# A change to a kernel

A Trainium2 kernel in raw Bass. Each change is traced through the code before it is run; then its result is given, and at the end why.

## The inputs

From the reference program:

~~~python
kernel_name = 'mk_vit_tower_postln_d1_tok_img768_r4_eac02f'
~~~

The reference program's inputs, by name, type and shape:

~~~text
x: float32 [16, 96, 96, 3]
L0_tok_W: float32 [768, 192]
L0_tok_b: float32 [192]
L0_attn_w_qkv: float32 [2304, 192]
L0_attn_w_out: float32 [192, 768]
L0_attn_b_out: float32 [192]
L0_attn_scale: float32 [12]
L0_ffn_Wr: float32 [192, 8]
L0_ffn_br: float32 [8]
L0_ffn_Wgu: float32 [8, 192, 384]
L0_ffn_bgu: float32 [8, 384]
L0_ffn_Wd: float32 [8, 192, 192]
L0_ffn_bd: float32 [8, 192]
~~~

## The kernel

This version passes the check below. Parts that the changes do not touch are left out, as marked.

~~~python
import math
import concourse.bass as bass
from concourse import mybir
from contextlib import ExitStack
D = 192
DA, DB = 128, 64
PD, NC = 768, 6
B, SEQ = 16, 36
T = B * SEQ
TH = T // 2
H, DH = 12, 64
NP = H // 2
E, FI = 8, 192
NPAIR = E // 2
NT = 3 * NPAIR
IMG = 3
GRP = IMG * SEQ
SIZES = [GRP] * (B // IMG) + [SEQ * (B % IMG)] * (B % IMG > 0)
OFFS = [GRP * g for g in range(len(SIZES))]
NG = len(SIZES)
NU = 2 * NG
BANK = 512
HB = 3
LN_EPS, NORM_EPS = 1e-5, 1e-8
ALPHA, LIMIT = 1.702, 7.0
MASKED = -2.0 ** 126
C_TOKB, C_BOUT, C_SCALE, C_BR, C_BGU, C_IOTA, C_WR, C_BD = 0, 2, 4, 10, 18, 42, 50, 66
C_SMALL = C_BD + D
TD = 96
LAST_LO = 2 * NT - 3
NACT = 6
XW = T + 2 * 128
STG = 6
STGW = 768
def vit_layer(nc, xw_in, w_qkv_a, w_qkv_b, w_out, w_gu_a, w_gu_b, w_down, small, out):
    f32, f32r, bf16, u32 = mybir.dt.float32, mybir.dt.float32r, mybir.dt.bfloat16, mybir.dt.uint32
    ALU = mybir.AluOpType
    ACT = mybir.ActivationFunctionType
    X = mybir.AxisListType.X
    ctx = ExitStack()
    with ctx:
        def sb(name, shape, dt=f32):
            return ctx.enter_context(nc.sbuf_tensor(name, shape, dt))
        def sem(name):
            return ctx.enter_context(nc.semaphore(name))
        def f(ap):
            return ap.bitcast(f32)
# ... lines 48 to 58 left out
        V = reg_x[:, 0:NG * PD].rearrange("p (g n) -> p g n", g=NG)
# ... lines 60 to 65 left out
        res = reg_q[:, 4032:5184].rearrange("p (j n) -> p j n", j=6)
        zs = reg_q[:, 5184:5760].rearrange("p (j n) -> p j n", j=3)
# ... lines 68 to 71 left out
        PT = reg_p[:, 12 * GRP:24 * GRP].rearrange("p (k n) -> p k n", k=2)
# ... lines 73 to 81 left out
        h1 = sb("h1", [128, 2, D])
        w2T = sb("w2T", [40, T], f32r)
        zstats = sb("zstats", [128, 3, 6])
        zmv = sb("zmv", [128, 2, 3, 2])
        zvar = sb("zvar", [128, 2, 3])
        zrstd = sb("zrstd", [128, 2, 3])
        ident = sb("ident", [128, 128])
        fold = sb("fold", [128, 128])
        minus_r = sb("minus_r", [128, 128], f32r)
        ident_r = sb("ident_r", [128, 128], f32r)
        onehot = sb("onehot", [40, E * 128], f32r)
        small_hi = sb("small_hi", [128, 16 + D], f32r)
        small_lo = sb("small_lo", [128, 16 + D], f32r)
# ... lines 95 to 118 left out
        ps = ctx.enter_context(nc.psum_tensor("ps", [128, 8, BANK], f32))
        def halves(bank):
            return ps[:, bank:bank + 2, 0:TH]
        def two(ap):
            return ap.rearrange("p (a n) -> p a n", a=2)
# ... lines 124 to 126 left out
        (s_filler, s_fill, s_sel, s_const, s_smprep, s_smhi, s_xhi, s_xlo, s_whi, s_wlod, s_wlop, s_tok, s_hthi, s_htlo, s_hb,
         s_qk, s_sq, s_raw, s_ssq, s_ssk, s_fold, s_ln1, s_root, s_ln2, s_r, s_v, s_vev, s_qn, s_kn0, s_kn,
         s_s, s_mx, s_sub, s_e, s_sum, s_rinv, s_p, s_pt, s_ptev, s_pv, s_oev, s_op,
         s_st, s_mv, s_ve, s_rstd, s_h1, s_ht, s_h1hi, s_h1lo, s_lgm, s_lg, s_top, s_gap, s_ti, s_idx, s_egap,
         s_rs, s_p1, s_sel0, s_sel1, s_w2, s_wt, s_w2hi, s_w2lo,
         s_gm, s_um, s_bm, s_g, s_glu, s_u, s_b, s_act, s_ahi, s_alo, s_alod, s_dn, s_z, s_zd, s_zt, s_zs,
         s_zst, s_zmv, s_zve, s_zrstd, s_res) = [
            sem(n) for n in (
                "s_filler s_fill s_sel s_const s_smprep s_smhi s_xhi s_xlo s_whi s_wlod s_wlop s_tok s_hthi s_htlo s_hb "
                "s_qk s_sq s_raw s_ssq s_ssk s_fold s_ln1 s_root s_ln2 s_r s_v s_vev s_qn s_kn0 s_kn "
                "s_s s_mx s_sub s_e s_sum s_rinv s_p s_pt s_ptev s_pv s_oev s_op "
                "s_st s_mv s_ve s_rstd s_h1 s_ht s_h1hi s_h1lo s_lgm s_lg s_top s_gap s_ti s_idx s_egap "
                "s_rs s_p1 s_sel0 s_sel1 s_w2 s_wt s_w2hi s_w2lo "
                "s_gm s_um s_bm s_g s_glu s_u s_b s_act s_ahi s_alo s_alod s_dn s_z s_zd s_zt s_zs "
                "s_zst s_zmv s_zve s_zrstd s_res").split()]
        pieces = []
        for s in range(3):
            pieces.append([(w_qkv_a[s], 0, 128)])
            pieces.append([(w_qkv_b[s], 0, 64), (w_qkv_b[s], 64, 128)])
        P_GU = [(6, 7), (8, 9), (11, 12), (14, 15)]
        P_WD = [10, 13, 16]
# ... lines 148 to 152 left out
        def raw_piece(k):
            return stage[:, k % STG, :]
        def arrival(k):
            return s_piece[k], 16 * len(pieces[k])
        def gu_place(s):
            return (s + 3) % NPAIR
        def piece_dst(k):
            if k < 6:
                return wqkv[:, k // 2, k % 2]
            s = [i for i in range(NPAIR) if k in P_GU[i]][0]
            return wgu[:, gu_place(s), P_GU[s].index(k)]
        def lo_done(k):
            return (s_wlod, k + 1) if k < 2 else (s_wlop, w_count(k))
        def w_count(k):
            return k - 1 + sum(1 for i in P_WD if i <= k)
        uses = [("qk", m) for m in range(10)] + [("sum", 0), ("qk", 10), ("qk", 11), ("v", 0), ("v", 1), ("sum", 1)]
        uses += [("v", g) for g in range(2, NG)]
        slot = {use: 2 * (n % 4) for n, use in enumerate(uses)}
        def slot_read(use):
            n = uses.index(use)
            if n < 4:
                return None
            kind, j = uses[n - 4]
            return {"qk": s_raw, "sum": s_ln1, "v": s_vev}[kind], j + 1
        def s_bank(u):
            return 2 * (u % 2)
        O_BANK, W_COL = 6, HB * GRP
        L_BANK, HT_COL, LG_COL = 7, D, D + 2 * GRP
        ACC = 6
        def place(n):
            return n if n < Z0_AT else n + 1
        Z0_AT = NT + 4
        def e_bank(n):
            return 3 * (place(n) % 2)
        def z_bank(a):
            return 3 * ((Z0_AT if a == 0 else 2 * NT + 1) % 2)
        block = ctx.enter_context(nc.Block())
        @block.sync
        def _(sp):
            for c in range(NC):
                sp.dma_start(xs[:, c], xw_in[c]).then_inc(s_x[c], 16)
                if c == 0:
                    sp.dma_start(sm[:, :], small).then_inc(s_small, 16)
            for k in range(len(pieces)):
                if k >= STG:
                    sp.wait_ge(*lo_done(k - STG))
                for src, p0, p1 in pieces[k]:
                    sp.dma_start(raw_piece(k)[p0:p1, :], src).then_inc(s_piece[k], 16)
                if k == 5:
                    sp.dma_start(wout[:, :, :], w_out).then_inc(s_wo, 16)
            for j in range(6):
                sp.wait_ge(s_res, j + 1)
                sp.dma_start(out[TD * j:TD * j + TD, :], res[0:TD, j, :]).then_inc(s_out, 16)
            sp.wait_ge(s_out, 16 * 6)
        @block.gpsimd
        def _(pool):
# ... lines 209 to 213 left out
            def fill(ap, base, pattern, value, n):
                pool.wait_ge(s_sel, n)
                nc.gpsimd.affine_select(out=ap, in_=ap, compare_op=ALU.not_equal, fill=value, base=base,
                                        pattern=pattern, channel_multiplier=1).then_inc(s_sel, 1)
# ... lines 218 to 227 left out
            def w_lo(k):
                pool.wait_ge(*arrival(k))
                pool.wait_ge(s_whi, k + 1)
                raw = raw_piece(k)
                if k in P_WD:
                    c = 4 * P_WD.index(k)
                    raw = raw.rearrange("p (c n) -> p c n", c=4)
                    nc.gpsimd.tensor_tensor(wd[:, c:c + 4, 256:384], raw[:, :, 0:DA], f(wd[:, c:c + 4, 0:DA]),
                                            ALU.subtract).then_inc(s_wlop, 1)
                    nc.gpsimd.tensor_tensor(wd[:, c:c + 4, 192:256], raw[:, :, DA:D], f(wd[:, c:c + 4, 128:192]),
                                            ALU.subtract).then_inc(s_wlop, 1)
                else:
                    dst = piece_dst(k)
                    if k >= 8:
                        pool.wait_ge(s_v, NG)
                    nc.gpsimd.tensor_tensor(dst[:, 1, :], raw, f(dst[:, 0, :]), ALU.subtract).then_inc(s_wlop, 1)
            def add_square(m):
                pool.wait_ge(s_sq, m + 1)
                if m > 7:
                    pool.wait_ge(s_ssk, m - 7)
                nc.gpsimd.tensor_tensor(ss[:, 1], ss[:, 1], sq[:, m % 3], ALU.add).then_inc(s_ssk, 1)
# ... lines 249 to 252 left out
            def k_norm(g):
                n, o = SIZES[g], OFFS[g]
                kk = qk[:, NP:2 * NP, o:o + n]
                if g == 1:
                    pool.wait_ge(s_r, 2)
                    pool.wait_ge(s_raw, 12)
                nc.gpsimd.tensor_tensor(kk, kk, rnorm[:, 1:2, o:o + n].to_broadcast([128, NP, n]),
                                        ALU.mult).then_inc(s_kn, 1)
            def probs(u):
                n = SIZES[u // 2]
                pool.wait_ge(s_rinv, u + 1)
                pp = Pr[0:n, u % 2, 0:6 * n].rearrange("p (h j) -> p h j", h=6)
                nc.gpsimd.tensor_tensor(pp, pp, rinv[0:n, u % 2, :].unsqueeze(2).to_broadcast([n, 6, n]),
                                        ALU.mult).then_inc(s_p, 1)
            def root(g, n, ve, done):
                pool.wait_ge(ve, g + 1)
                nc.gpsimd.tensor_tensor(rstd[0:n, :], var_e[0:n, :], half[0:n, :], ALU.pow).then_inc(done, 1)
            def gap_exp(g):
                n = SIZES[g]
                pool.wait_ge(s_gap, g + 1)
                nc.gpsimd.tensor_tensor(rt[0:n, 3:4], euler[0:n, :], rt[0:n, 2:3], ALU.pow).then_inc(s_egap, 1)
            def z_root(a):
                pool.wait_ge(s_zve, a + 1)
                nc.gpsimd.tensor_tensor(zrstd[0:TD, a, :], zvar[0:TD, a, :], half[0:TD, :].to_broadcast([TD, 3]),
                                        ALU.pow).then_inc(s_zrstd, 1)
            def act_lo(n):
                pool.wait_ge(s_ahi, n + 1)
                nc.gpsimd.tensor_tensor(acts[:, n % NACT, 1], act_f[:, n % 4], f(acts[:, n % NACT, 0]),
                                        ALU.subtract).then_inc(s_alo, 1)
# ... lines 282 to 296 left out
            gap_exp(4)
            act_lo(0)
            root(5, SIZES[5], s_ve, s_rstd)
            act_lo(1)
            w_lo(14)
            gap_exp(5)
            act_lo(2)
            w_lo(15)
            act_lo(3)
            w_lo(16)
            for n in range(4, 2 * NT - 3):
                act_lo(n)
                if n == NT + 6:
                    z_root(0)
            z_root(1)
        @block.scalar
        def _(act):
            def x_hi(c):
                act.wait_ge(s_x[c], 16)
                nc.scalar.activation(xw[:, c, 0, :], xs[:, c, :], ACT.Copy).then_inc(s_xhi, 1)
            def w_hi(k):
                act.wait_ge(*arrival(k))
                raw = raw_piece(k)
                if k in P_WD:
                    c = 4 * P_WD.index(k)
                    dst = wd[:, c:c + 4, 0:D]
                    raw = raw.rearrange("p (c n) -> p c n", c=4)
                else:
                    dst = piece_dst(k)[:, 0, :]
                    if k >= 8:
                        act.wait_ge(s_v, NG)
                nc.scalar.activation(dst, raw, ACT.Copy).then_inc(s_whi, 1)
            x_hi(0)
# ... lines 330 to 335 left out
            for t in range(2):
                act.wait_ge(s_tok, 2 * NC - 1 + t)
                nc.scalar.activation(two(hT[:, t]), halves(4 + 2 * t), ACT.Identity,
                                     bias=sm[:, C_TOKB + t:C_TOKB + t + 1]).then_inc(s_hthi, 1)
            def h_bias(t):
                act.wait_ge(s_htlo, t + 1)
                act.wait_ge(s_smprep, 4)
                nc.scalar.activation(two(hb[:, t]), halves(4 + 2 * t), ACT.Identity,
                                     bias=tbo[:, t:t + 1]).then_inc(s_hb, 1)
            h_bias(0)
            h_bias(1)
            def square(m):
                act.wait_ge(s_qk, m + 1)
                if 4 <= m % NP:
                    act.wait_ge(s_ssk if m >= NP else s_ssq, m % NP - 3)
                elif m > NP:
                    act.wait_ge(s_ssq, 5)
                dst = ss[:, m // NP] if m % NP == 0 else sq[:, m % 3]
                nc.scalar.activation(two(dst), halves(slot["qk", m]), ACT.Square).then_inc(s_sq, 1)
            def norm(t):
                act.wait_ge(s_fold, t + 1)
                nc.scalar.activation(two(rnorm[:, t]), halves(slot["sum", t]), ACT.Ln, bias=tiny[:, :]).then_inc(s_ln1, 1)
                act.wait_ge(s_ln1, t + 1)
                nc.scalar.activation(rnorm[:, t], rnorm[:, t], ACT.Exp, scale=0.5).then_inc(s_root, 1)
                act.wait_ge(s_root, t + 1)
                nc.scalar.activation(rnorm[:, t], rnorm[:, t], ACT.Ln, bias=small_eps[:, :]).then_inc(s_ln2, 1)
                act.wait_ge(s_ln2, t + 1)
                nc.scalar.activation(rnorm[:, t], rnorm[:, t], ACT.Exp, scale=-0.5).then_inc(s_r, 1)
            def v_evac(g):
                n = SIZES[g]
                act.wait_ge(s_v, g + 1)
                nc.scalar.activation(V[0:n, g].rearrange("p (a n) -> p a n", a=2),
                                     ps[0:n, slot["v", g]:slot["v", g] + 2, 0:PD // 2], ACT.Copy).then_inc(s_vev, 1)
            w_hi(2)
            for m in range(10):
                square(m)
                if m in (0, 1, 2, 3, 4):
                    w_hi(m + 3)
            act.wait_ge(s_const, 1)
            square(10)
            square(11)
            norm(0)
            v_evac(0)
            v_evac(1)
            norm(1)
            for g in range(2, NG):
                v_evac(g)
            def exps(u):
                n = SIZES[u // 2]
                act.wait_ge(s_sub, u + 1)
                if u >= 2:
                    act.wait_ge(s_pt, u - 1)
                b = s_bank(u)
                nc.scalar.activation(Pr[0:n, u % 2, 0:6 * n].rearrange("p (b n) -> p b n", b=2),
                                     ps[0:n, b:b + 2, 0:HB * n], ACT.Exp).then_inc(s_e, 1)
            def pt_evac(u):
                n = SIZES[u // 2]
                act.wait_ge(s_pt, u + 1)
                if u >= 2:
                    act.wait_ge(s_pv, u - 1)
                nc.scalar.activation(PT[0:n, u % 2, 0:6 * n].rearrange("p (b n) -> p b n", b=2),
                                     ps[0:n, 4:6, 0:HB * n], ACT.Copy).then_inc(s_ptev, 1)
            def o_evac(u):
# ... lines 399 to 403 left out
                nc.scalar.activation(oT[:, g % 2, 3 * j:3 * j + 3, 0:n],
                                     ps[:, O_BANK, 0:HB * n].rearrange("p (m n) -> p m n", m=3), ACT.Copy)\
                    .then_inc(s_oev, 1)
            def h1_evac(g):
                n, o = SIZES[g], OFFS[g]
                act.wait_ge(s_ht, g + 1)
                nc.scalar.activation(h1T[:, 0:2, o:o + n],
                                     ps[:, L_BANK, HT_COL:HT_COL + 2 * n].rearrange("p (k n) -> p k n", k=2),
                                     ACT.Copy).then_inc(s_h1hi, 1)
            def w2_hi(g):
                n, o = SIZES[g], OFFS[g]
                act.wait_ge(s_wt, g + 1)
                nc.scalar.activation(w2T[:, o:o + n], ps[0:40, O_BANK, W_COL:W_COL + n], ACT.Copy).then_inc(s_w2hi, 1)
            def expert(n):
                act.wait_ge(s_g, n + 1)
                nc.scalar.activation(glu[:, n % 4], glu[:, n % 4], ACT.Gelu_apprx_sigmoid).then_inc(s_glu, 1)
            def act_hi(n):
                act.wait_ge(s_act, n + 1)
                if n >= NACT:
                    act.wait_ge(s_dn, n - NACT + 1)
                nc.scalar.activation(acts[:, n % NACT, 0], act_f[:, n % 4], ACT.Copy).then_inc(s_ahi, 1)
            def z_copy(a):
                act.wait_ge(s_dn, NT * (a + 1))
                if a == 1:
                    act.wait_ge(s_zt, 1)
                nc.scalar.activation(zT[:, 0], ps[:, ACC, 0:TH], ACT.Copy).then_inc(s_z, 1)
            def z_evac():
                act.wait_ge(s_zt, 1)
                nc.scalar.activation(zs[0:TD, 0:2, :], ps[0:TD, z_bank(0), 0:2 * D].rearrange("p (i n) -> p i n", i=2),
                                     ACT.Copy).then_inc(s_zs, 1)
                nc.scalar.activation(zs[0:TD, 2, :], ps[0:TD, z_bank(0) + 1, 0:D], ACT.Copy).then_inc(s_zs, 1)
            for k in range(0, NU):
                if k < NU:
# ... lines 437 to 448 left out
            pt_evac(11)
            h1_evac(4)
            w2_hi(3)
            expert(0)
            o_evac(11)
            w_hi(14)
            expert(1)
            act_hi(0)
            w_hi(15)
            w2_hi(4)
            expert(2)
            act_hi(1)
            w_hi(16)
            h1_evac(5)
            expert(3)
            act_hi(2)
            expert(4)
            act_hi(3)
            w2_hi(5)
            expert(5)
            act_hi(4)
            expert(6)
            act_hi(5)
            for n in range(7, 2 * NT):
                expert(n)
                act_hi(n - 1)
                if n == NT + 3:
                    z_copy(0)
                if n == NT + 4:
                    z_evac()
            act_hi(2 * NT - 1)
            z_copy(1)
        @block.vector
        def _(dve):
            def x_lo(c):
                dve.wait_ge(s_x[c], 16)
                dve.wait_ge(s_xhi, c + 1)
                nc.vector.tensor_tensor(xw[:, c, 1, :], xs[:, c, :], f(xw[:, c, 0, :]), ALU.subtract).then_inc(s_xlo, 1)
            def w_lo(k):
                dve.wait_ge(*arrival(k))
                dve.wait_ge(s_whi, k + 1)
                dst = piece_dst(k)
                nc.vector.tensor_tensor(dst[:, 1, :], raw_piece(k), f(dst[:, 0, :]), ALU.subtract).then_inc(s_wlod, 1)
# ... lines 492 to 521 left out
            def raw(m):
                dve.wait_ge(s_sq, m + 1)
                if m < NP:
                    nc.vector.tensor_scalar(two(qk[:, m]), halves(slot["qk", m]), inv_scale[:, m:m + 1], None,
                                            ALU.mult).then_inc(s_raw, 1)
                else:
                    nc.vector.tensor_copy(two(qk[:, m]), halves(slot["qk", m])).then_inc(s_raw, 1)
            def add_square(m):
                if m > 1:
                    dve.wait_ge(s_ssq, m - 1)
                nc.vector.tensor_tensor(ss[:, 0], ss[:, 0], sq[:, m % 3], ALU.add).then_inc(s_ssq, 1)
            def q_norm(g):
                n, o = SIZES[g], OFFS[g]
                qq = qk[:, 0:NP, o:o + n]
                if g == 0:
                    dve.wait_ge(s_r, 1)
                    dve.wait_ge(s_raw, NP)
                nc.vector.tensor_tensor(qq, qq, rnorm[:, 0:1, o:o + n].to_broadcast([128, NP, n]),
                                        ALU.mult).then_inc(s_qn, 1)
            def first_k():
                kk = qk[:, NP:2 * NP, 0:GRP]
                dve.wait_ge(s_r, 2)
                dve.wait_ge(s_raw, 12)
                nc.vector.tensor_tensor(kk, kk, rnorm[:, 1:2, 0:GRP].to_broadcast([128, NP, GRP]),
                                        ALU.mult).then_inc(s_kn0, 1)
            dve.wait_ge(s_smprep, 4)
            raw(0)
            for m in range(1, 12):
                raw(m)
                if m < NP:
                    add_square(m)
            q_norm(0)
            q_norm(1)
            first_k()
            def row_max(u):
                n = SIZES[u // 2]
                dve.wait_ge(s_s, u + 1)
                if u >= 2:
                    dve.wait_ge(s_sub, u - 1)
                b = s_bank(u)
                nc.vector.reduce_max(mx_r[0:n, u % 2, :].rearrange("p (b h) -> p b h", b=2),
                                     ps[0:n, b:b + 2, 0:HB * n].rearrange("p b (h j) -> p b h j", h=HB),
                                     X).then_inc(s_mx, 1)
# ... lines 565 to 573 left out
            def statistics(g, src, st_done, mv_done, ve_done):
                n = src.shape[0]
                nc.vector.bn_stats(stats[0:n, :], src).then_inc(st_done, 1)
                dve.wait_ge(st_done, g + 1)
                nc.vector.bn_aggr(mv[0:n, :], stats[0:n, :]).then_inc(mv_done, 1)
                dve.wait_ge(mv_done, g + 1)
                nc.vector.tensor_scalar_add(var_e[0:n, :], mv[0:n, 1:2], LN_EPS).then_inc(ve_done, 1)
            def ln1_stats(g):
                n = SIZES[g]
                dve.wait_ge(s_op, g + 1)
                if g >= 1:
                    dve.wait_ge(s_h1, g)
                statistics(g, ps[0:n, L_BANK, 0:D], s_st, s_mv, s_ve)
            def ln1(g):
                n = SIZES[g]
                dve.wait_ge(s_rstd, g + 1)
                if g >= 2:
                    dve.wait_ge(s_ht, g - 1)
                nc.vector.tensor_scalar(h1[0:n, g % 2, 0:D], ps[0:n, L_BANK, 0:D], mv[0:n, 0:1], rstd[0:n, 0:1],
                                        ALU.subtract, ALU.mult).then_inc(s_h1, 1)
            def h1_lo(g):
                n, o = SIZES[g], OFFS[g]
                dve.wait_ge(s_h1hi, g + 1)
                nc.vector.tensor_tensor(h1T[:, 2, o:o + n], ps[:, L_BANK, HT_COL:HT_COL + n], f(h1T[:, 0, o:o + n]),
                                        ALU.subtract).then_inc(s_h1lo, 1)
                nc.vector.tensor_tensor(h1T[up, 1, o:o + n], ps[up, L_BANK, HT_COL + n:HT_COL + 2 * n],
                                        f(h1T[up, 1, o:o + n]), ALU.subtract).then_inc(s_h1lo, 1)
            def router_top(g):
                n = SIZES[g]
                dve.wait_ge(s_lgm, g + 1)
                nc.vector.tensor_tensor(lg[0:n, :], ps[0:n, L_BANK, LG_COL:LG_COL + 8], sm[0:n, C_BR:C_BR + 8],
                                        ALU.add).then_inc(s_lg, 1)
                dve.wait_ge(s_lg, g + 1)
                nc.vector.max(top[0:n, :], lg[0:n, :]).then_inc(s_top, 1)
                dve.wait_ge(s_top, g + 1)
                nc.vector.tensor_tensor(rt[0:n, 2:3], top[0:n, 1:2], top[0:n, 0:1], ALU.subtract).then_inc(s_gap, 1)
                nc.vector.max_index(top_i[0:n, :], top[0:n, :], lg[0:n, :]).then_inc(s_ti, 1)
                dve.wait_ge(s_ti, g + 1)
                nc.vector.tensor_copy(rt[0:n, 0:2], top_i[0:n, 0:2]).then_inc(s_idx, 1)
            def router_weights(g):
                n = SIZES[g]
                iota = sm[0:n, C_IOTA:C_IOTA + 8]
                dve.wait_ge(s_egap, g + 1)
                nc.vector.tensor_scalar_add(rt[0:n, 6:7], rt[0:n, 3:4], 1.0).then_inc(s_rs, 1)
                dve.wait_ge(s_idx, g + 1)
                nc.vector.tensor_scalar(sel[0:n, 0], iota, rt[0:n, 1:2], rt[0:n, 3:4], ALU.is_equal,
                                        ALU.mult).then_inc(s_sel0, 1)
                dve.wait_ge(s_rs, g + 1)
                nc.vector.reciprocal(rt[0:n, 4:5], rt[0:n, 6:7]).then_inc(s_p1, 1)
                dve.wait_ge(s_sel0, g + 1)
                nc.vector.scalar_tensor_tensor(out=sel[0:n, 1], in0=iota, scalar=rt[0:n, 0:1], in1=sel[0:n, 0],
                                               op0=ALU.is_equal, op1=ALU.add).then_inc(s_sel1, 1)
                dve.wait_ge(s_sel1, g + 1)
                dve.wait_ge(s_p1, g + 1)
                if g >= 1:
                    dve.wait_ge(s_wt, g)
                nc.vector.tensor_scalar(w2[0:n, :].rearrange("p (a e) -> p a e", a=2)[:, :, 0:8],
                                        sel[0:n, 1:2, :].to_broadcast([n, 2, 8]), rt[0:n, 4:5], None,
                                        ALU.mult).then_inc(s_w2, 1)
            def w2_lo(g):
                n, o = SIZES[g], OFFS[g]
                dve.wait_ge(s_w2hi, g + 1)
                nc.vector.tensor_tensor(w2T[32:40, o:o + n], ps[32:40, O_BANK, W_COL:W_COL + n],
                                        f(w2T[32:40, o:o + n]), ALU.subtract).then_inc(s_w2lo, 1)
            def expert_in(n):
                c = n % NT
                s, k = divmod(c, 3)
                cg = C_BGU + 6 * s + k
                b = e_bank(n)
                dve.wait_ge(s_gm, n + 1)
                if n >= 4:
                    dve.wait_ge(s_act, n - 3)
                nc.vector.tensor_scalar(glu[:, n % 4], ps[:, b, 0:TH], sm[:, cg:cg + 1], LIMIT,
                                        ALU.add, ALU.min).then_inc(s_g, 1)
                dve.wait_ge(s_um, n + 1)
                nc.vector.tensor_scalar(upw[:, n % 4], ps[:, b + 1, 0:TH], bup1[:, c:c + 1], LIMIT + 1,
                                        ALU.add, ALU.min).then_inc(s_u, 1)
                if n >= 1:
                    expert_act(n - 1)
                dve.wait_ge(s_bm, n + 1)
                dve.wait_ge(s_u, n + 1)
                nc.vector.scalar_tensor_tensor(out=upw[:, n % 4], in0=upw[:, n % 4], scalar=1.0 - LIMIT,
                                               in1=ps[:, b + 2, 0:TH], op0=ALU.max, op1=ALU.mult).then_inc(s_b, 1)
            def expert_act(n):
                dve.wait_ge(s_glu, n + 1)
                dve.wait_ge(s_b, n + 1)
                if n >= 4:
                    dve.wait_ge(s_alo, min(n - 3, LAST_LO))
                nc.vector.tensor_tensor(act_f[:, n % 4], upw[:, n % 4], glu[:, n % 4], ALU.mult).then_inc(s_act, 1)
            def act_lo(n):
                dve.wait_ge(s_ahi, n + 1)
                nc.vector.tensor_tensor(acts[:, n % NACT, 1], act_f[:, n % 4], f(acts[:, n % NACT, 0]),
                                        ALU.subtract).then_inc(s_alod, 1)
            def z_tail(a):
                dve.wait_ge(s_dn, NT * (a + 1))
                if a == 1:
                    dve.wait_ge(s_zt, 1)
                nc.vector.tensor_copy(zT[:, 1], ps[:, ACC + 1, 0:TH]).then_inc(s_zd, 1)
            def z_tile(a, i):
                if a == 0:
                    return zs[0:TD, i, :]
                return ps[0:TD, z_bank(1) + i // 2, D * (i % 2):D * (i % 2) + D]
            def ln2_stats(a):
                if a == 0:
                    dve.wait_ge(s_zs, 2)
                else:
                    dve.wait_ge(s_zt, 2)
                for i in range(3):
                    nc.vector.bn_stats(zstats[0:TD, i, :], z_tile(a, i)).then_inc(s_zst, 1)
                for i in range(3):
                    dve.wait_ge(s_zst, 3 * a + i + 1)
                    nc.vector.bn_aggr(zmv[0:TD, a, i, :], zstats[0:TD, i, :]).then_inc(s_zmv, 1)
                dve.wait_ge(s_zmv, 3 * a + 3)
                nc.vector.tensor_scalar_add(zvar[0:TD, a, :], zmv[0:TD, a, :, 1], LN_EPS).then_inc(s_zve, 1)
            def ln2_scale(a):
                dve.wait_ge(s_zrstd, a + 1)
                for i in range(3):
                    nc.vector.tensor_scalar(res[0:TD, 3 * a + i, :], z_tile(a, i), zmv[0:TD, a, i, 0:1],
                                            zrstd[0:TD, a, i:i + 1], ALU.subtract, ALU.mult).then_inc(s_res, 1)
            row_max(0)
            for k in range(0, NU):
                if k >= 4 and k % 2 == 0 and k // 2 - 2 < NG:
                    ln1_stats(k // 2 - 2)
                if k >= 7 and k % 2 == 1 and k // 2 - 3 < NG:
                    w2_lo(k // 2 - 3)
                if k + 1 < NU:
                    row_max(k + 1)
                if k >= 5 and k % 2 == 1 and k // 2 - 2 < NG:
                    router_top(k // 2 - 2)
                if k >= 4 and k % 2 == 0 and k // 2 - 2 < NG:
                    ln1(k // 2 - 2)
                if k < NU:
                    sum_recip(k)
                if k >= 4 and k % 2 == 0 and k // 2 - 2 < NG:
                    h1_lo(k // 2 - 2)
                if k >= 5 and k % 2 == 1 and k // 2 - 2 < NG:
                    router_weights(k // 2 - 2)
                if k % 2 == 0 and 2 + k // 2 < NG:
                    q_norm(2 + k // 2)
            ln1_stats(4)
            ln1(4)
            expert_in(0)
            h1_lo(4)
            w2_lo(3)
            expert_in(1)
            router_top(4)
            expert_in(2)
            router_weights(4)
            ln1_stats(5)
            expert_in(3)
            ln1(5)
            w2_lo(4)
            expert_in(4)
            h1_lo(5)
            router_top(5)
            expert_in(5)
            router_weights(5)
            expert_in(6)
            w2_lo(5)
            for n in range(7, 2 * NT):
                expert_in(n)
                if n == 2 * NT - 1:
                    act_lo(2 * NT - 3)
                if n == NT + 3:
                    z_tail(0)
                if n == NT + 6:
                    ln2_stats(0)
                if n == NT + 7:
                    ln2_scale(0)
            expert_act(2 * NT - 1)
            act_lo(2 * NT - 2)
            act_lo(2 * NT - 1)
            z_tail(1)
            ln2_stats(1)
            ln2_scale(1)
        @block.tensor
        def _(pe):
            mm = nc.tensor.matmul
            def keep_warm(n):
                for _ in range(n):
                    mm(ps[:, 3, :], filler[:, 0:128], filler[:, :], start=True, stop=True)
# ... lines 755 to 768 left out
            def wide(bank, w_a, w_b, x, a):
                cols = slice(TH * a, TH * a + TH)
                out_ap = ps[:, bank, 0:TH]
                mm(out_ap, w_a(0), x[:, 0, cols], start=True, stop=False)
                mm(out_ap, w_a(1), x[:, 0, cols], start=False, stop=False)
                mm(out_ap, w_a(0), x[:, 2, cols], start=False, stop=False)
                mm(out_ap, w_b(0), x[:, 1, cols], start=False, stop=False)
                return mm(out_ap, w_b(1), x[:, 1, cols], start=False, stop=True)
# ... lines 777 to 808 left out
            def norm_sum(t):
                pe.wait_ge(s_sel, 7)
                pe.wait_ge(s_ssk if t else s_ssq, 5)
                pe.wait_ge(*slot_read(("sum", t)))
                for a in range(2):
                    last = mm(ps[:, slot["sum", t] + a, 0:TH], fold[:, :], ss[:, t, TH * a:TH * a + TH],
                              start=True, stop=True)
                last.then_inc(s_fold, 1)
            def v_proj(g):
                n, o = SIZES[g], OFFS[g]
                if g == 0:
                    pe.wait_ge(*lo_done(5))
                pe.wait_ge(*slot_read(("v", g)))
                tok = slice(o, o + n)
                for a in range(2):
                    cols = slice(PD // 2 * a, PD // 2 * (a + 1))
                    out_ap = ps[0:n, slot["v", g] + a, 0:PD // 2]
                    mm(out_ap, hT[:, 0, tok], wqkv[:, 2, 0, 0, cols], start=True, stop=False)
                    mm(out_ap, hT[:, 0, tok], wqkv[:, 2, 0, 1, cols], start=False, stop=False)
                    mm(out_ap, hT[:, 2, tok], wqkv[:, 2, 0, 0, cols], start=False, stop=False)
                    mm(out_ap, hT[:, 1, tok], wqkv[:, 2, 1, 0, cols], start=False, stop=False)
                    last = mm(out_ap, hT[:, 1, tok], wqkv[:, 2, 1, 1, cols], start=False, stop=True)
                last.then_inc(s_v, 1)
            keep_warm(2)
            first_qk()
            for m in range(1, 10):
                qk_unit(m)
            norm_sum(0)
            qk_unit(10)
            qk_unit(11)
            v_proj(0)
            v_proj(1)
            norm_sum(1)
            for g in range(2, NG):
                v_proj(g)
            def scores(u):
                g, j = divmod(u, 2)
                n, o = SIZES[g], OFFS[g]
                b = s_bank(u)
                if u == 0:
                    pe.wait_ge(s_const, 1)
                if u < 2:
                    pe.wait_ge(s_vev, u + 3)
                else:
                    pe.wait_ge(s_e, u - 1)
                for i in range(2):
                    mm(ps[0:n, b + i, 0:HB * n], mask_l[:, 0:n],
                       mask_r[:, :].rearrange("p (h j) -> p h j", h=HB)[:, :, 0:n], start=True, stop=False,
                       skip_group_check=True)
                pe.wait_ge(s_qn, g + 1)
                if g == 0:
                    pe.wait_ge(s_kn0, 1)
                else:
                    pe.wait_ge(s_kn, g)
                for m in range(3):
                    for i in range(2):
                        r = slice(64 * i, 64 * i + 64)
                        last = mm(ps[0:n, b + i, m * n:(m + 1) * n], qk[r, 3 * j + m, o:o + n],
                                  qk[r, NP + 3 * j + m, o:o + n], start=False, stop=False, skip_group_check=True)
                last.then_inc(s_s, 1)
            def subtract_max(u):
                n = SIZES[u // 2]
                b = s_bank(u)
                pe.wait_ge(s_mx, u + 1)
                for i in range(2):
                    last = mm(ps[0:n, b + i, 0:HB * n], minus_r[0:n, 0:n],
                              mx_r[0:n, u % 2, HB * i:HB * i + HB].unsqueeze(2).to_broadcast([n, HB, n]),
                              start=False, stop=True, skip_group_check=True)
                last.then_inc(s_sub, 1)
            def p_transpose(u):
                n = SIZES[u // 2]
                if u == 0:
                    pe.wait_ge(s_vev, NG - 1)
                else:
                    pe.wait_ge(s_ptev, u)
# ... lines 884 to 889 left out
            def weighted(u):
                g, j = divmod(u, 2)
                n = SIZES[g]
                pe.wait_ge(s_ptev, u + 1)
                if u == 0:
                    pe.wait_ge(s_vev, NG)
                else:
                    pe.wait_ge(s_oev, u)
                if u >= 5 and u % 2 == 1:
                    pe.wait_ge(s_w2lo, (u - 3) // 2)
                for m in range(3):
                    for i in range(2):
                        c = 128 * (3 * j + m) + 64 * i
                        last = mm(ps[64 * i:64 * i + 64, O_BANK, m * n:(m + 1) * n], V[0:n, g, c:c + 64],
                                  PT[0:n, u % 2, (3 * i + m) * n:(3 * i + m + 1) * n], start=True, stop=True)
                last.then_inc(s_pv, 1)
            def project(g):
                n, o = SIZES[g], OFFS[g]
                pe.wait_ge(s_oev, 2 * g + 2)
                if g == 0:
                    pe.wait_ge(s_wo, 16)
                    pe.wait_ge(s_hb, 2)
                else:
                    pe.wait_ge(s_h1, g)
                    pe.wait_ge(s_h1lo, 2 * g)
                    pe.wait_ge(s_lg, g)
                tok = slice(o, o + n)
                for m in range(NP):
                    mm(ps[0:n, L_BANK, 0:D], oT[:, g % 2, m, 0:n], wout[:, m, :], start=(m == 0), stop=False,
                       skip_group_check=True)
                mm(ps[0:n, L_BANK, 0:DA], hb[:, 0, tok], ident[:, :], start=False, stop=False, skip_group_check=True)
                mm(ps[0:n, L_BANK, DA:D], hb[0:64, 1, tok], ident[0:64, 0:DB], start=False, stop=True,
                   skip_group_check=True).then_inc(s_op, 1)
            def h1_transpose(g):
                n = SIZES[g]
                pe.wait_ge(s_h1, g + 1)
                nc.tensor.transpose(ps[:, L_BANK, HT_COL:HT_COL + n], h1[0:n, g % 2, 0:DA], ident[0:n, 0:n])
                for i in range(2):
                    last = mm(ps[64 * i:64 * i + 64, L_BANK, HT_COL + n:HT_COL + 2 * n], h1[0:n, g % 2, DA:D],
                              ident[0:n, 0:n], start=True, stop=True, skip_group_check=True)
                last.then_inc(s_ht, 1)
            def logits(g):
                n, o = SIZES[g], OFFS[g]
                tok = slice(o, o + n)
                pe.wait_ge(s_h1lo, 2 * (g + 1))
                out_ap = ps[0:n, L_BANK, LG_COL:LG_COL + 8]
                a_hi, a_lo, b_hi, b_lo = small_hi[:, 0:8], small_lo[:, 0:8], small_hi[:, 8:16], small_lo[:, 8:16]
                mm(out_ap, h1T[:, 0, tok], a_hi, start=True, stop=False, skip_group_check=True)
                mm(out_ap, h1T[:, 0, tok], a_lo, start=False, stop=False, skip_group_check=True)
                mm(out_ap, h1T[:, 2, tok], a_hi, start=False, stop=False, skip_group_check=True)
                mm(out_ap, h1T[:, 1, tok], b_hi, start=False, stop=False, skip_group_check=True)
                mm(out_ap, h1T[:, 1, tok], b_lo, start=False, stop=True, skip_group_check=True).then_inc(s_lgm, 1)
            def w_transpose(g):
                n = SIZES[g]
                pe.wait_ge(s_w2, g + 1)
                pe.wait_ge(s_oev, min(2 * g + 5, NU))
                nc.tensor.transpose(ps[0:40, O_BANK, W_COL:W_COL + n], w2[0:n, 0:40], ident[0:n, 0:n]).then_inc(s_wt, 1)
            def expert(n):
                a, c = divmod(n, NT)
                s, k = divmod(c, 3)
                cols = slice(TH * a, TH * a + TH)
                b = e_bank(n)
                if n == 0:
                    pe.wait_ge(s_e, NU)
                    pe.wait_ge(s_h1lo, 6)
                    pe.wait_ge(s_w2lo, 3)
                if n == 1:
                    pe.wait_ge(s_ptev, NU)
                if n == NT:
                    pe.wait_ge(s_h1lo, 2 * NG)
                if a == 0 and k == 0:
                    pe.wait_ge(*lo_done(P_GU[s][1]))
                back = [q for q in range(2 * NT) if place(q) == place(n) - 2]
                if place(n) - 2 == Z0_AT:
                    pe.wait_ge(s_zs, 2)
                for u in range(2):
                    if back:
                        pe.wait_ge((s_g, s_u)[u], back[0] + 1)
                    part = slice(384 * u + 128 * k, 384 * u + 128 * k + 128)
                    last = wide(b + u, lambda j: wgu[:, gu_place(s), 0, j, part],
                                lambda j: wgu[:, gu_place(s), 1, j, part], h1T, a)
                    last.then_inc((s_gm, s_um)[u], 1)
                if back:
                    pe.wait_ge(s_b, back[0] + 1)
                if n == NT:
                    pe.wait_ge(s_w2lo, NG)
                first = 256 * s + (0, 128, 64)[k]
                mm(ps[:, b + 2, 0:TH], onehot[:, first:first + 128], w2T[:, cols], start=True, stop=True)\
                    .then_inc(s_bm, 1)
            def residual(a):
                if a == 0:
                    pe.wait_ge(s_oev, NU)
                    pe.wait_ge(s_w2lo, NG)
                    pe.wait_ge(s_lg, NG)
                else:
                    pe.wait_ge(s_z, 1)
                    pe.wait_ge(s_zd, 1)
                cols = slice(TH * a, TH * a + TH)
                mm(ps[:, ACC, 0:TH], ident_r[:, :], h1T[:, 0, cols], start=True, stop=False, skip_group_check=True)
                mm(ps[:, ACC, 0:TH], ident_r[:, :], h1T[:, 2, cols], start=False, stop=False, skip_group_check=True)
                mm(ps[:, ACC + 1, 0:TH], ident_r[:, :], h1T[:, 1, cols], start=True, stop=False, skip_group_check=True)
                for part in (bd_hi, bd_lo):
                    mm(ps[:, ACC, 0:TH], part[:, 0:DA], w2T[:, cols], start=False, stop=False, skip_group_check=True)
                    mm(ps[0:64, ACC + 1, 0:TH], part[:, DA:D], w2T[:, cols], start=False, stop=False,
                       skip_group_check=True)
            def down(n):
                a, c = divmod(n, NT)
                if a == 0 and c % 4 == 0:
                    pe.wait_ge(*lo_done(P_WD[c // 4]))
                pe.wait_ge(*((s_alo, n + 1) if n < LAST_LO else (s_alod, n + 1 - LAST_LO)))
                hi, lo = acts[:, n % NACT, 0], acts[:, n % NACT, 1]
                end = c == NT - 1
# ... lines 1002 to 1007 left out
            def z_tiles(a):
# ... lines 1009 to 1017 left out
                for i in range(3):
                    o = D * (i % 2)
                    tok = slice(TD * i, TD * i + TD)
                    nc.tensor.transpose(ps[0:TD, b + i // 2, o:o + DA], zT[:, 0, tok], ident[:, :])
                    last = mm(ps[0:TD, b + i // 2, o + DA:o + D], zT[:, 1, tok], fold[:, 0:DB], start=True, stop=True)
                last.then_inc(s_zt, 1)
            scores(0)
            for k in range(0, NU):
                if k < NU:
                    subtract_max(k)
                if k + 1 < NU:
                    scores(k + 1)
                if k >= 5 and k % 2 == 1:
                    logits(k // 2 - 2)
                if 2 <= k < NU + 2:
                    weighted(k - 2)
                if 1 <= k < NU + 1:
                    p_transpose(k - 1)
                if k >= 4 and k % 2 == 0 and k // 2 - 2 < NG:
                    h1_transpose(k // 2 - 2)
                if k >= 6 and k % 2 == 0 and k // 2 - 3 < NG:
                    w_transpose(k // 2 - 3)
                if k >= 3 and k % 2 == 1 and k // 2 - 1 < NG:
                    project(k // 2 - 1)
            expert(0)
            weighted(10)
            p_transpose(11)
            h1_transpose(4)
            w_transpose(3)
            expert(1)
            weighted(11)
            logits(4)
            expert(2)
            project(5)
            expert(3)
            w_transpose(4)
            h1_transpose(5)
            expert(4)
            logits(5)
            expert(5)
            expert(6)
            w_transpose(5)
            expert(7)
            residual(0)
            for n in range(8, 2 * NT):
                expert(n)
                if n == NT + 4:
                    residual(1)
                    z_tiles(0)
# ... lines 1067 to 1074 left out
def kernel(x, L0_tok_W, L0_tok_b, L0_attn_w_qkv, L0_attn_w_out, L0_attn_b_out, L0_attn_scale, L0_ffn_Wr, L0_ffn_br,
# ... lines 1076 to 1079 left out
    def arr(a):
        return np.asarray(a)
# ... lines 1082 to 1087 left out
    def tiles(a):
        lead = a.shape[0]
        a = a.reshape(lead, NPAIR, 2, 2, FI)
        full = a[..., :DA].transpose(0, 1, 3, 2, 4).reshape(lead, NPAIR, 2, 2 * DA)
        rest = a[..., DA:].transpose(0, 1, 3, 2, 4).reshape(lead, NPAIR, 2, 2 * DB)
        return np.concatenate([full, rest], axis=3).reshape(lead, NPAIR, 6 * 128)
# ... lines 1094 to 1113 left out
    for name, a in ins.items():
        arrays[name] = np.ascontiguousarray(a)
        aps.append(nc.dram_tensor(name, a.shape, mybir.dt.float32, kind="ExternalInput").ap())
    out = nc.dram_tensor("out", (T, D), mybir.dt.float32, kind="ExternalOutput").ap()
# ... lines 1118 to 1121 left out
~~~

## The check

Each version is built for the chip and then run in the instruction-level simulator with its race detector on. The run must end, and the outputs must be finite and agree with the reference within bounds. A version can fail by a data race, a semaphore race, a deadlock, NaN or inf, wrong values, a read of memory that it has not written, or a refusal by the build. The simulator fills memory that was never written with NaN and refuses most reads of bytes that still belong to an earlier tile.

## Change 1, to the kernel above

~~~diff
--- before.py
+++ after.py
@@ -27,7 +27,7 @@
 C_TOKB, C_BOUT, C_SCALE, C_BR, C_BGU, C_IOTA, C_WR, C_BD = 0, 2, 4, 10, 18, 42, 50, 66
 C_SMALL = C_BD + D
 TD = 96
-LAST_LO = 2 * NT - 3
+LAST_LO = 2 * NT - 2
 NACT = 6
 XW = T + 2 * 128
 STG = 6
@@ -85,6 +85,7 @@
         zmv = sb("zmv", [128, 2, 3, 2])
         zvar = sb("zvar", [128, 2, 3])
         zrstd = sb("zrstd", [128, 2, 3])
+        znb = sb("znb", [128, 3])
         ident = sb("ident", [128, 128])
         fold = sb("fold", [128, 128])
         minus_r = sb("minus_r", [128, 128], f32r)
@@ -130,7 +131,7 @@
          s_st, s_mv, s_ve, s_rstd, s_h1, s_ht, s_h1hi, s_h1lo, s_lgm, s_lg, s_top, s_gap, s_ti, s_idx, s_egap,
          s_rs, s_p1, s_sel0, s_sel1, s_w2, s_wt, s_w2hi, s_w2lo,
          s_gm, s_um, s_bm, s_g, s_glu, s_u, s_b, s_act, s_ahi, s_alo, s_alod, s_dn, s_z, s_zd, s_zt, s_zs,
-         s_zst, s_zmv, s_zve, s_zrstd, s_res) = [
+         s_zst, s_zmv, s_zve, s_zrstd, s_znb, s_res) = [
             sem(n) for n in (
                 "s_filler s_fill s_sel s_const s_smprep s_smhi s_xhi s_xlo s_whi s_wlod s_wlop s_tok s_hthi s_htlo s_hb "
                 "s_qk s_sq s_raw s_ssq s_ssk s_fold s_ln1 s_root s_ln2 s_r s_v s_vev s_qn s_kn0 s_kn "
@@ -138,7 +139,7 @@
                 "s_st s_mv s_ve s_rstd s_h1 s_ht s_h1hi s_h1lo s_lgm s_lg s_top s_gap s_ti s_idx s_egap "
                 "s_rs s_p1 s_sel0 s_sel1 s_w2 s_wt s_w2hi s_w2lo "
                 "s_gm s_um s_bm s_g s_glu s_u s_b s_act s_ahi s_alo s_alod s_dn s_z s_zd s_zt s_zs "
-                "s_zst s_zmv s_zve s_zrstd s_res").split()]
+                "s_zst s_zmv s_zve s_zrstd s_znb s_res").split()]
         pieces = []
         for s in range(3):
             pieces.append([(w_qkv_a[s], 0, 128)])
@@ -304,9 +305,9 @@
             w_lo(15)
             act_lo(3)
             w_lo(16)
-            for n in range(4, 2 * NT - 3):
+            for n in range(4, LAST_LO):
                 act_lo(n)
-                if n == NT + 6:
+                if n == NT + 8:
                     z_root(0)
             z_root(1)
         @block.scalar
@@ -364,6 +365,7 @@
             def v_evac(g):
                 n = SIZES[g]
                 act.wait_ge(s_v, g + 1)
+                act.wait_ge(s_vev, g)
                 nc.scalar.activation(V[0:n, g].rearrange("p (a n) -> p a n", a=2),
                                      ps[0:n, slot["v", g]:slot["v", g] + 2, 0:PD // 2], ACT.Copy).then_inc(s_vev, 1)
             w_hi(2)
@@ -375,11 +377,8 @@
             square(10)
             square(11)
             norm(0)
-            v_evac(0)
-            v_evac(1)
             norm(1)
-            for g in range(2, NG):
-                v_evac(g)
+            v_evac(4)
             def exps(u):
                 n = SIZES[u // 2]
                 act.wait_ge(s_sub, u + 1)
@@ -422,6 +421,11 @@
                 if n >= NACT:
                     act.wait_ge(s_dn, n - NACT + 1)
                 nc.scalar.activation(acts[:, n % NACT, 0], act_f[:, n % 4], ACT.Copy).then_inc(s_ahi, 1)
+            def z_scale(i):
+                act.wait_ge(s_zrstd, 1)
+                act.wait_ge(s_znb, 1)
+                nc.scalar.activation(res[0:TD, i, :], zs[0:TD, i, :], ACT.Identity, bias=znb[0:TD, i:i + 1],
+                                     scale=zrstd[0:TD, 0, i:i + 1]).then_inc(s_res, 1)
             def z_copy(a):
                 act.wait_ge(s_dn, NT * (a + 1))
                 if a == 1:
@@ -455,27 +459,31 @@
             expert(1)
             act_hi(0)
             w_hi(15)
-            w2_hi(4)
             expert(2)
             act_hi(1)
+            expert(3)
+            h1_evac(5)
+            w2_hi(4)
+            act_hi(2)
             w_hi(16)
-            h1_evac(5)
-            expert(3)
-            act_hi(2)
             expert(4)
             act_hi(3)
-            w2_hi(5)
             expert(5)
             act_hi(4)
             expert(6)
             act_hi(5)
             for n in range(7, 2 * NT):
                 expert(n)
+                if n == 7:
+                    w2_hi(5)
                 act_hi(n - 1)
                 if n == NT + 3:
                     z_copy(0)
                 if n == NT + 4:
                     z_evac()
+                if n == 2 * NT - 2:
+                    for i in range(3):
+                        z_scale(i)
             act_hi(2 * NT - 1)
             z_copy(1)
         @block.vector
@@ -538,6 +546,13 @@
                     dve.wait_ge(s_raw, NP)
                 nc.vector.tensor_tensor(qq, qq, rnorm[:, 0:1, o:o + n].to_broadcast([128, NP, n]),
                                         ALU.mult).then_inc(s_qn, 1)
+            def v_evac(g):
+                n = SIZES[g]
+                dve.wait_ge(s_v, g + 1)
+                if g == NG - 1:
+                    dve.wait_ge(s_vev, g)
+                nc.vector.tensor_copy(V[0:n, g].rearrange("p (a n) -> p a n", a=2),
+                                      ps[0:n, slot["v", g]:slot["v", g] + 2, 0:PD // 2]).then_inc(s_vev, 1)
             def first_k():
                 kk = qk[:, NP:2 * NP, 0:GRP]
                 dve.wait_ge(s_r, 2)
@@ -550,9 +565,13 @@
                 raw(m)
                 if m < NP:
                     add_square(m)
+            v_evac(0)
+            v_evac(1)
             q_norm(0)
+            v_evac(2)
+            v_evac(3)
+            first_k()
             q_norm(1)
-            first_k()
             def row_max(u):
                 n = SIZES[u // 2]
                 dve.wait_ge(s_s, u + 1)
@@ -673,24 +692,25 @@
                 if a == 0:
                     return zs[0:TD, i, :]
                 return ps[0:TD, z_bank(1) + i // 2, D * (i % 2):D * (i % 2) + D]
-            def ln2_stats(a):
+            def ln2_stats(a, i):
                 if a == 0:
                     dve.wait_ge(s_zs, 2)
                 else:
                     dve.wait_ge(s_zt, 2)
-                for i in range(3):
-                    nc.vector.bn_stats(zstats[0:TD, i, :], z_tile(a, i)).then_inc(s_zst, 1)
-                for i in range(3):
-                    dve.wait_ge(s_zst, 3 * a + i + 1)
-                    nc.vector.bn_aggr(zmv[0:TD, a, i, :], zstats[0:TD, i, :]).then_inc(s_zmv, 1)
+                nc.vector.bn_stats(zstats[0:TD, i, :], z_tile(a, i)).then_inc(s_zst, 1)
+                dve.wait_ge(s_zst, 3 * a + i + 1)
+                nc.vector.bn_aggr(zmv[0:TD, a, i, :], zstats[0:TD, i, :]).then_inc(s_zmv, 1)
+            def ln2_var(a):
                 dve.wait_ge(s_zmv, 3 * a + 3)
                 nc.vector.tensor_scalar_add(zvar[0:TD, a, :], zmv[0:TD, a, :, 1], LN_EPS).then_inc(s_zve, 1)
             def ln2_scale(a):
                 dve.wait_ge(s_zrstd, a + 1)
+                dve.wait_ge(s_res, 3)
                 for i in range(3):
                     nc.vector.tensor_scalar(res[0:TD, 3 * a + i, :], z_tile(a, i), zmv[0:TD, a, i, 0:1],
                                             zrstd[0:TD, a, i:i + 1], ALU.subtract, ALU.mult).then_inc(s_res, 1)
             row_max(0)
+            v_evac(5)
             for k in range(0, NU):
                 if k >= 4 and k % 2 == 0 and k // 2 - 2 < NG:
                     ln1_stats(k // 2 - 2)
@@ -718,13 +738,13 @@
             expert_in(1)
             router_top(4)
             expert_in(2)
+            ln1_stats(5)
             router_weights(4)
-            ln1_stats(5)
+            ln1(5)
             expert_in(3)
-            ln1(5)
+            h1_lo(5)
             w2_lo(4)
             expert_in(4)
-            h1_lo(5)
             router_top(5)
             expert_in(5)
             router_weights(5)
@@ -732,19 +752,23 @@
             w2_lo(5)
             for n in range(7, 2 * NT):
                 expert_in(n)
-                if n == 2 * NT - 1:
-                    act_lo(2 * NT - 3)
                 if n == NT + 3:
                     z_tail(0)
-                if n == NT + 6:
-                    ln2_stats(0)
-                if n == NT + 7:
-                    ln2_scale(0)
+                if NT + 6 <= n < NT + 9:
+                    ln2_stats(0, n - NT - 6)
+                if n == NT + 9:
+                    ln2_var(0)
+                if n == NT + 10:
+                    dve.wait_ge(s_zrstd, 1)
+                    nc.vector.scalar_tensor_tensor(out=znb[0:TD, :], in0=zmv[0:TD, 0, :, 0], scalar=-1.0,
+                                                   in1=zrstd[0:TD, 0, :], op0=ALU.mult, op1=ALU.mult).then_inc(s_znb, 1)
+            act_lo(2 * NT - 2)
             expert_act(2 * NT - 1)
-            act_lo(2 * NT - 2)
             act_lo(2 * NT - 1)
             z_tail(1)
-            ln2_stats(1)
+            for i in range(3):
+                ln2_stats(1, i)
+            ln2_var(1)
             ln2_scale(1)
         @block.tensor
         def _(pe):
@@ -839,8 +863,8 @@
             v_proj(0)
             v_proj(1)
             norm_sum(1)
-            for g in range(2, NG):
-                v_proj(g)
+            v_proj(2)
+            v_proj(3)
             def scores(u):
                 g, j = divmod(u, 2)
                 n, o = SIZES[g], OFFS[g]
@@ -1022,6 +1046,7 @@
                     last = mm(ps[0:TD, b + i // 2, o + DA:o + D], zT[:, 1, tok], fold[:, 0:DB], start=True, stop=True)
                 last.then_inc(s_zt, 1)
             scores(0)
+            v_proj(4)
             for k in range(0, NU):
                 if k < NU:
                     subtract_max(k)
@@ -1029,6 +1054,8 @@
                     scores(k + 1)
                 if k >= 5 and k % 2 == 1:
                     logits(k // 2 - 2)
+                if k == 0:
+                    v_proj(5)
                 if 2 <= k < NU + 2:
                     weighted(k - 2)
                 if 1 <= k < NU + 1:
@@ -1050,14 +1077,14 @@
             expert(2)
             project(5)
             expert(3)
+            h1_transpose(5)
             w_transpose(4)
-            h1_transpose(5)
             expert(4)
             logits(5)
             expert(5)
             expert(6)
+            expert(7)
             w_transpose(5)
-            expert(7)
             residual(0)
             for n in range(8, 2 * NT):
                 expert(n)
~~~

### Trace

1. The diff, in order:
- `LAST_LO` goes from 21 to 22 (NT = 12).
- `znb` [128, 3] and semaphore `s_znb` are new.
- Pool's act_lo loop ends at `LAST_LO`; z_root(0) moves to n == NT + 8 = 20.
- `v_evac` for groups 0 to 3 and 5 moves from scalar to vector; scalar keeps group 4 and waits on `s_vev`.
- New scalar `z_scale` writes `res` tiles 0 to 2 and increments `s_res`.
- Scalar's h1_evac(5), w2_hi(4) and w2_hi(5) are reordered.
- Vector's q_norm(1), first_k, ln1_stats(5), ln1(5) and h1_lo(5) are reordered.
- `ln2_stats` is split per tile, with `ln2_var` apart; the `znb` computation is new; act_lo(22) moves before expert_act(23).
- Tensor's v_proj(4) follows scores(0), and v_proj(5) follows scores(1).
- Tensor's h1_transpose(5) precedes w_transpose(4), and expert(7) precedes w_transpose(5).

2. Are the `s_vev` increments from two engines ordered? Vector makes values 1 to 4. Scalar's group 4 runs `act.wait_ge(s_vev, g)` with 4 and makes 5. Vector's group 5 waits for 5 and makes 6. Each value has one meaning.

3. PSUM slots in `uses`: v0 is n=13, banks 2-3; v1 n=14, banks 4-5; sum1 n=15, banks 6-7; v2 banks 0-1; v3 banks 2-3; v4 banks 4-5; v5 banks 6-7. scores(0) on banks 0-1 waits for `s_vev` 3, so v2 is out. scores(1) on banks 2-3 waits for 4, so v3 is out. v_proj(4) waits for `s_vev` 2 (v1), and v_proj(5) for `s_ln1` 2 (sum1). p_transpose(0) waits for `s_vev` 5, and weighted(0) on bank 6 for 6. The banks are handed over properly.

4. Can the attention start jam? scores(0) needs `s_kn0`, from first_k, which needs `s_r` 2 from norm(1). norm(1) needs `s_fold` 2 from norm_sum(1), issued before v_proj(2). Vector's v_evac(3) needs v_proj(3), which waits only for `s_vev` 1. Scalar's v_evac(4) comes after norm(1), and v_proj(4) after scores(0). Vector issues row_max(0) before v_evac(5), so subtract_max(0) and then v_proj(5) can run. No cycle there. exps(0) may now run beside v_proj(5); whether `Pr` aliases `hT` lies in left-out lines, so nothing is concluded.

5. The lo halves: Pool makes act_lo 0 to 21, so `s_alo` reaches 22; vector makes 22 and 23 as `s_alod` 1 and 2. down(22) waits for `s_alod` 22+1-22 = 1 and down(23) for 2. expert_act(23) waits for `s_alo` min(20, 22) = 20, which covers the reuse of `act_f` slot 3 after n=19. These counts agree.

6. The LN2 path for a=0: stats run at n = 18, 19, 20, `ln2_var(0)` at 21, `znb` at 22. Pool blocks in z_root(0) after act_lo(20). Vector reaches ln2_var(0) after expert_in(21), whose expert_act(20) needs `s_alo` 17, already reached. `znb` = -mean*rstd, both inputs [96, 3] in SBUF. z_scale reads it after `s_znb` 1 and computes z*rstd - mean*rstd, matching the subtract and multiply. `s_res` 1 to 3 come from scalar, and vector waits for 3 before making 4 to 6. This is sound.

7. Reordered group 5, first part. Vector: expert_in(2), ln1_stats(5), router_weights(4), ln1(5), expert_in(3), h1_lo(5), w2_lo(4). Tensor: project(5), expert(3), h1_transpose(5), w_transpose(4). Scalar: expert(3), h1_evac(5), w2_hi(4), act_hi(2). project(5) needs `s_lg` 5, given by router_top(4) before expert_in(2). root(5) on Pool follows act_lo(0), which needs only expert_act(0). Scalar's expert(3) needs `s_g` 4 from expert_in(3), whose expert_act(2) needs `s_glu` 3, already given. h1_lo(5) then gets `s_h1hi` 6, and w2_lo(4) gets `s_w2hi` 5. This part runs.

8. Tail of the w2 path: who makes `s_w2hi` 6, and what precedes it? The scalar list is now expert(6), act_hi(5), then the loop. At n=7 it runs `expert(n)`, then `if n == 7: w2_hi(5)`, then act_hi(6). Scalar's expert(7) begins with `act.wait_ge(s_g, n + 1)`, a wait for `s_g` >= 8. Before the change, w2_hi(5) stood before expert(5).

9. Who makes `s_g` 8? Only `expert_in` increments `s_g`, once per call, so value 8 belongs to expert_in(7). Vector's order is expert_in(5), router_weights(5), expert_in(6), `w2_lo(5)`, then `for n in range(7, 2 * NT): expert_in(n)`. The diff leaves `w2_lo(5)` ahead of that loop. After expert_in(6), `s_g` is 7.

10. w2_lo(5) opens with `dve.wait_ge(s_w2hi, g + 1)`, a wait for 6. `s_w2hi` rises once per w2_hi call, and the sixth is w2_hi(5), behind scalar's expert(7). So vector waits for scalar to issue w2_hi(5), while scalar waits for vector to issue expert_in(7). Each engine issues its stream in order: the Trainium skill's architecture page gives each its own instruction stream and program counter, synchronised only by semaphores. Neither can pass its wait.

11. Could tensor release either one? Its expert(7) waits for `s_g`, `s_u` and `s_b` of n=5, all 6, and those are met. w_transpose(5) waits for `s_w2` 6, given by router_weights(5), so `s_wt` 6 arrives. Neither `s_g` nor `s_w2hi` is incremented by tensor. Pool increments neither as well. Tensor's own move of expert(7) is harmless, and the cycle stays closed on every schedule.

12. Weighing: steps 2 to 7 show no earlier certain fault in the printed lines. The cycle of steps 8 to 10 does not depend on timing: scalar stands at `s_g` >= 8 with 7, vector at `s_w2hi` >= 6 with 5. It is met before any output is stored. The forecast is a deadlock.

Verdict before the run: it deadlocks (chance of passing: 2 in 100).

### Result

The version deadlocked.

~~~text
DeadlockException: Deadlock detected!
simulate(): machine quiescent with 20 timeline(s) still parked — deadlock:
  core 0 I-1163: parked on SemWait { wait: SyncWait { sync_type: semaphore, id: 189, ant_name: Some("s_w2hi"), wait_mode: sem_ge_imm, wait_value: Some(6), wait_reg: None }, receive_overhead_ns: 7 }
  core 0 I-2358: parked on SemWait { wait: SyncWait { sync_type: semaphore, id: 190, ant_name: Some("s_w2lo"), wait_mode: sem_ge_imm, wait_value: Some(6), wait_reg: None }, receive_overhead_ns: 12 }
  core 0 I-281: parked on SemWait { wait: SyncWait { sync_type: semaphore, id: 199, ant_name: Some("s_ahi"), wait_mode: sem_ge_imm, wait_value: Some(7), wait_reg: None }, receive_overhead_ns: 35 }
[cut]
~~~

## Trying a fix

Steps 8 to 10 found this. The vector park on `s_w2hi` 6 is `w2_lo(5)`. The `s_w2lo` 6 park is tensor's `residual(0)`; `s_ahi` 7 is Pool's `act_lo(6)`. Vector must issue `expert_in(7)` before `w2_lo(5)`, matching the new scalar and tensor order.

~~~diff
--- before.py
+++ after.py
@@ -750,7 +750,8 @@
             router_weights(5)
             expert_in(6)
-            w2_lo(5)
             for n in range(7, 2 * NT):
                 expert_in(n)
+                if n == 7:
+                    w2_lo(5)
                 if n == NT + 3:
                     z_tail(0)
~~~

`expert_in(7)` needs only tensor's expert(7) and earlier activations, so it gives `s_g` 8. Scalar then runs `w2_hi(5)`, vector `w2_lo(5)`, and `residual(0)` gets `s_w2lo` 6, letting the downs feed `act_hi(6)`. No count or memory total changes. The remaining risk is a later fault that the deadlock hid, in the second LN2 path or the left-out down schedule; the printed waits there agree, so passing is likely. Chance of passing: 88 in 100.

The patched version passed the check.

The run confirms that the cycle is gone and that nothing behind it fails the check; the patched version was not run on a chip. The patch cures the fault with no wait added or dropped, and keeps the change's scalar and tensor order.

Two phrases were too strong. "Vector must issue" overlooks the other place, `w2_hi(5)` before scalar's loop. "Needs only" omits Pool: `dve.wait_ge(s_alo, min(n - 3, LAST_LO))` asks for 3 in `expert_act(6)`.

## Why change 1 failed

An in-order engine holds everything behind an unmet wait, so two engines hang when each wait's producer stands behind the other's wait. This comes from the code's waits, with the skill's overview page giving each engine its own instruction stream. The messages print vector's park on `s_w2hi` 6; scalar's park on `s_g` 8 is not among the lines printed and follows from the code. Before the change, `w2_hi(5)` stood ahead of scalar's `expert(5)`.

A chip would hang too: the skill's debugging page lists unsatisfiable semaphore waits as a cause of hangs.

The trace in hindsight. The forecast was right, and steps 8 to 10 decided it. The recount agrees: seven `expert_in` calls precede `w2_lo(5)`, and five `w2_hi` calls precede scalar's `expert(7)`. Step 11 holds that tensor's `expert(7)` needs only 6 of each count from n = 5. Step 7 is wrong in one detail: Pool's `act_lo(0)` does not need only `expert_act(0)`. It waits for `s_ahi` 1, which scalar's `act_hi(0)` gives after its `expert(1)`. Both stand early enough, so step 7's conclusion holds.

Step 4 left open whether `Pr` aliases `hT`, because those lines are left out. The patched version keeps that order and passed, so no race was reported there; the chip remains untested on it. That pass also bears out the `s_vev` handover of step 2 and the `znb` path of step 6 in simulation.

To carry over. When a semaphore-linked step is moved past another on one engine's in-order stream, compare its new place with its consumer's place on the other engine: here `w2_hi(5)` went behind a wait for `expert_in(7)` while `w2_lo(5)` still stood ahead of `expert_in(7)`.
